# A change to a kernel

A Trainium2 kernel in Tile for eight cores. Each change is traced through the code before it is run; then its result is given, and at the end why.

## The reference

~~~python
import numpy as np
import jax
import jax.numpy as jnp
def _softmax(x, axis=-1):
    return jax.nn.softmax(x, axis=axis)
def _gelu(x):
    return jax.nn.gelu(x, approximate=True)
def _silu(x):
    return jax.nn.silu(x)
def _sigmoid(x):
    return jax.nn.sigmoid(x)
def _layernorm(x, axis=-1, eps=1e-05):
    m = jnp.mean(x, axis=axis, keepdims=True)
    v = jnp.var(x, axis=axis, keepdims=True)
    return (x - m) / jnp.sqrt(v + eps)
def _scatter_add(tgt, idx, src, axis=0):
    return tgt.at[idx].add(src)
def _segment_sum(src, seg, n):
    return jax.ops.segment_sum(src, seg, n)
kernel_name = 'mk_adaln_d1_jaxref_r8_377d10'
def setup_float32(seed: int=0):
    np.random.seed(seed)
    _w = jnp.asarray
    def _L0_attn_setup():
        import jax, jax.numpy as jnp
        import numpy as np
        B, T, C = (4, 512, 128)
        key = jax.random.key(0)
        x = jax.random.normal(key, (B, T, C), dtype=jnp.float32)
        return {'x': x}
    _L0_attn_in = _L0_attn_setup()
    def _L0_ffn_setup():
        import jax, jax.numpy as jnp
        import numpy as np
        B, SEQ, D, E, F = (4, 128, 128, 8, 512)
        CAPACITY = 2
        key = jax.random.key(0)
        ks = jax.random.split(key, 8)
        x = jax.random.normal(ks[0], (B, SEQ, D), jnp.float32)
        gate_weight = jax.random.normal(ks[1], (E, D), jnp.float32) * 0.006
        W1 = jax.random.normal(ks[2], (E, D, F), jnp.float32) * (1.0 / np.sqrt(D))
        b1 = jnp.zeros((E, F), jnp.float32)
        W2 = jax.random.normal(ks[3], (E, F, D), jnp.float32) * (1.0 / np.sqrt(F))
        b2 = jnp.zeros((E, D), jnp.float32)
        Ws1 = jax.random.normal(ks[4], (D, F), jnp.float32) * (1.0 / np.sqrt(D))
        bs1 = jnp.zeros((F,), jnp.float32)
        Ws2 = jax.random.normal(ks[5], (F, D), jnp.float32) * (1.0 / np.sqrt(F))
        bs2 = jnp.zeros((D,), jnp.float32)
        return {'x': x, 'gate_weight': gate_weight, 'W1': W1, 'b1': b1, 'W2': W2, 'b2': b2, 'Ws1': Ws1, 'bs1': bs1, 'Ws2': Ws2, 'bs2': bs2}
    _L0_ffn_in = _L0_ffn_setup()
    _L0_c = _w((lambda *s: np.random.randn(*s).astype(np.float32) * 0.05)(2, 128))
    _L0_wmod = _w((lambda *s: np.random.randn(*s).astype(np.float32) * 0.05)(128, 6 * 128) * 128 ** (-0.5))
    _d = {'L0_attn_x': _L0_attn_in['x'], 'L0_ffn_gate_weight': _L0_ffn_in['gate_weight'], 'L0_ffn_W1': _L0_ffn_in['W1'], 'L0_ffn_b1': _L0_ffn_in['b1'], 'L0_ffn_W2': _L0_ffn_in['W2'], 'L0_ffn_b2': _L0_ffn_in['b2'], 'L0_ffn_Ws1': _L0_ffn_in['Ws1'], 'L0_ffn_bs1': _L0_ffn_in['bs1'], 'L0_ffn_Ws2': _L0_ffn_in['Ws2'], 'L0_ffn_bs2': _L0_ffn_in['bs2'], 'L0_c': _L0_c, 'L0_wmod': _L0_wmod}
    _x0 = _d['L0_attn_x']
    _d['L0_attn_x'] = jax.random.normal(jax.random.fold_in(jax.random.key(0), 1), (2, 2048, 128), dtype=_x0.dtype)
    del _x0
    return _d
def reference_float32(L0_attn_x, L0_ffn_gate_weight, L0_ffn_W1, L0_ffn_b1, L0_ffn_W2, L0_ffn_b2, L0_ffn_Ws1, L0_ffn_bs1, L0_ffn_Ws2, L0_ffn_bs2, L0_c, L0_wmod):
    def _L0_attn_ref(x):
        import jax, jax.numpy as jnp
        import numpy as np
        B, T, C = (4, 512, 128)
        t = x.shape[1]
        tril = jnp.tril(jnp.ones((t, t), dtype=x.dtype))
        wei = jnp.where(tril == 0, -jnp.inf, jnp.zeros((t, t), dtype=x.dtype))
        wei = jax.nn.softmax(wei, axis=-1)
        out = jnp.einsum('ts,bsc->btc', wei, x)
        return out
    def _L0_ffn_ref(x, gate_weight, W1, b1, W2, b2, Ws1, bs1, Ws2, bs2):
        import jax, jax.numpy as jnp
        import numpy as np
        B, SEQ, D, E, F = (4, 128, 128, 8, 512)
        CAPACITY = 2
        Bb, s, Dd = x.shape
        Ee = gate_weight.shape[0]
        xf = x.reshape(-1, Dd)
        S = xf.shape[0]
        logits = xf @ gate_weight.T
        scores = jax.nn.softmax(logits, axis=-1).T
        k = S * CAPACITY
        vals, idx = jax.lax.top_k(scores.reshape(-1), k)
        eidx = idx // S
        tidx = idx % S
        gate = jnp.zeros((Ee, S), x.dtype).at[eidx, tidx].add(vals)
        h = jax.nn.gelu(jnp.einsum('sd,edf->esf', xf, W1) + b1[:, None, :], approximate=True)
        y = jnp.einsum('esf,efd->esd', h, W2) + b2[:, None, :]
        out = jnp.einsum('es,esd->sd', gate, y)
        shared = jax.nn.gelu(xf @ Ws1 + bs1, approximate=True) @ Ws2 + bs2
        out = out + shared
        return out.reshape(Bb, s, Dd)
    x = L0_attn_x
    mod = (_silu(L0_c) @ L0_wmod).reshape(L0_c.shape[0], 6, 1, -1)
    sa, ca, ga, sb, cb, gb = (mod[:, 0], mod[:, 1], mod[:, 2], mod[:, 3], mod[:, 4], mod[:, 5])
    ga = (2 * (ga >= 0) - 1) * jnp.maximum(jnp.abs(ga), 0.25)
    gb = (2 * (gb >= 0) - 1) * jnp.maximum(jnp.abs(gb), 0.25)
    h = _layernorm(x, axis=-1) * (1 + ca) + sa
    x = x + ga * _L0_attn_ref(h)
    h = _layernorm(x, axis=-1) * (1 + cb) + sb
    x = x + gb * _L0_ffn_ref(h, L0_ffn_gate_weight, L0_ffn_W1, L0_ffn_b1, L0_ffn_W2, L0_ffn_b2, L0_ffn_Ws1, L0_ffn_bs1, L0_ffn_Ws2, L0_ffn_bs2)
    return x
_drawn_inputs = setup_float32
def setup_float32(seed=0):
    import zlib
    import numpy as np
    out = dict(_drawn_inputs(seed))
    spreads = {'L0_ffn_b1': (0.0, 2.0),
     'L0_ffn_b2': (0.0, 0.8),
     'L0_ffn_bs1': (0.0, 0.515),
     'L0_ffn_bs2': (0.0, 0.34)}
    factors = {}
    for name, (base, spread) in spreads.items():
        noise = np.random.default_rng([zlib.crc32(name.encode()), seed]).standard_normal(out[name].shape)
        drawn = base * np.exp(spread * noise) if base else spread * noise
        out[name] = jnp.asarray(drawn.astype(out[name].dtype))
    for name, factor in factors.items():
        out[name] = (out[name] * factor).astype(out[name].dtype)
    return out
def setup_inputs():
    return {k: jnp.asarray(v).astype(jnp.bfloat16) for k, v in setup_float32(0).items()}
def reference(**inputs):
    out = reference_float32(**{k: v.astype(jnp.float32) for k, v in inputs.items()})
    return jax.tree.map(lambda v: v.astype(jnp.bfloat16), out)
~~~

## The kernel

This version passes the check below.

~~~python
import numpy as np
import ml_dtypes
from concourse import mybir
import concourse.bass as bass
AF = mybir.ActivationFunctionType
ALU = mybir.AluOpType
AX = mybir.AxisListType
F32 = mybir.dt.float32
BF = mybir.dt.bfloat16
I16 = mybir.dt.int16
T = 512
KTOP = 8192.0
D = 128
E = 8
ALPHA = 0.25
RG = [list(range(8))]
def input_shard_spec():
    return {
        "L0_attn_x": ("core_a", ("core_b", "hbm"), None),
        "L0_c": ("core_a", None),
    }
def _tables():
    bf = ml_dtypes.bfloat16
    p = np.arange(128)
    caus = np.zeros((8, 128, 8, 128), np.float32)
    pref = np.zeros((8, 33, 4, 128), np.float32)
    pref[:, 32] = 1.0
    for r in range(8):
        for j in range(4):
            inv = 1.0 / (512 * (r % 4) + 4 * p + j + 1.0)
            caus[r, :, j, :] = (p[:, None] <= p[None, :]) * inv[None, :]
            caus[r, :, 4 + j, :] = (p[:, None] < p[None, :]) * inv[None, :]
            for s in range(8):
                if s // 4 == r // 4 and s < r:
                    pref[r, s, j, :] = inv
    f32c = np.zeros((128, 196), np.float32)
    f32c[:, :128] = np.eye(128) - 1.0 / 128
    f32c[:, 128:160] = np.repeat(np.eye(32), 4, axis=0)
    f32c[:, 160:192] = np.repeat(np.arange(32)[:, None] > np.arange(32)[None, :], 4, axis=0)
    f32c[:, 192:196] = np.arange(128)[:, None] % 4 == np.arange(4)[None, :]
    cst = np.zeros((128, 520), np.uint16)
    cst[:, :392] = f32c.view(np.uint16)
    cst[:, 392:] = np.eye(128).astype(bf).view(np.uint16)
    return (caus.reshape(8, 128, 1024).astype(bf), pref.reshape(8, 33, 512).astype(bf), cst.view(bf))
def kernel(tc, ins, outs):
    nc = tc.nc
    ET = mybir.EngineType
    caus_np, pref_np, cst_np = _tables()
    caus_d = nc.inline_tensor(caus_np, "tab_caus")
    pref_d = nc.inline_tensor(pref_np, "tab_pref")
    cst_d = nc.inline_tensor(cst_np, "tab_cst")
    with tc.sbuf_pool(name="sb", bufs=1) as sb, tc.sbuf_pool(name="wk", bufs=4) as wk, \
            tc.psum_pool(name="psb", bufs=2) as psb, tc.psum_pool(name="psy", bufs=2) as psy, \
            tc.psum_pool(name="psa", bufs=1) as psa, tc.psum_pool(name="psm", bufs=1) as psm:
        slots = sb.tile([8, 128], BF, name="slots")
        hall = [sb.tile([128, 8, 32], F32, name=f"hall{k}") for k in range(2)]
        every = [sb.tile([128, 8, n * D], BF, name=f"every{k}") for k, n in enumerate((2, 2))]
        with tc.collective(replica_groups=RG, shared_outs=[t[:] for t in (slots, *hall, *every)], sems=6) as cc:
            with tc.manual_schedule(engines={ET.PE, ET.DVE, ET.Activation, ET.SP, ET.Pool}):
                _body(tc, cc, ins, outs, (caus_d, pref_d, cst_d), sb, wk, psb, psy, psa, psm, slots, hall, every)
class _Plan:
    LAT = {"PE": 0.2, "ACT": 0.15, "DVE": 0.13, "Pool": 0.15, "SP": 0.1}
    AHEAD = {"PE": 0.2, "ACT": 0.1, "DVE": 0.3, "Pool": 1.2, "SP": 0.0}
    def __init__(self):
        self.ops = {}
    def add(self, name, eng, dur, prio, fn, deps=(), t0=0.0, tail=0.0):
        assert name not in self.ops
        self.ops[name] = dict(eng=eng, dur=dur, prio=prio, fn=fn, deps=list(deps), t0=t0, tail=tail)
    def run(self):
        left, end, free, order = dict(self.ops), {}, {e: 0.0 for e in self.LAT}, []
        while left:
            best = None
            for eng in self.LAT:
                cand = []
                for n, o in left.items():
                    if o["eng"] == eng and all(d in end for d in o["deps"]):
                        r = o["t0"]
                        for d in o["deps"]:
                            p = self.ops[d]
                            same = p["eng"] == eng and eng in ("PE", "ACT", "Pool") and not p["tail"]
                            r = max(r, end[d] + p["tail"] + (0.0 if same else self.LAT[p["eng"]]))
                        cand.append((max(r, free[eng]), n, o))
                if not cand:
                    continue
                first = min(c[0] for c in cand)
                s, n, o = min((c for c in cand if c[0] <= first + (self.AHEAD[eng] if c[2]["prio"] < 0 else 0.0)),
                              key=lambda c: (c[2]["prio"], c[0]))
                if best is None or s < best[0]:
                    best = (s, n, o)
            s, n, o = best
            end[n] = s + o["dur"]
            free[o["eng"]] = end[n]
            order.append((s, len(order), n))
            del left[n]
        for s, _, n in sorted(order):
            self.ops[n]["fn"]()
        return order
def _after(tc, later, earlier):
    tc.add_manual_dep(later.ins, earlier.ins.name,
                      mybir.DependencyInfo(mybir.DependencyClass.Sync, mybir.DependencyReason.DATA),
                      reason="keep the DMA queues free for the exchange")
def _body(tc, cc, ins, outs, tabs, sb, wk, psb, psy, psa, psm, slots, hall, every):
    nc = tc.nc
    V, S, P, G = nc.vector, nc.scalar, nc.tensor, nc.gpsimd
    x, c, wmod = ins["L0_attn_x"], ins["L0_c"], ins["L0_wmod"]
    caus_d, pref_d, cst_d = tabs
    sem_x, sem_h0, sem_h1, *sem_o = cc.sems
    xt = sb.tile([128, 4, D], BF, name="xt")
    nc.sync.dma_start(out=xt[:], in_=x[0].rearrange("(p j) d -> p j d", j=4))
    cT = sb.tile([128, 1], BF, name="cT")
    nc.scalar.dma_start(out=cT[:], in_=c[:, :].rearrange("o d -> d o"))
    wm = sb.tile([128, 768], BF, name="wm")
    nc.sync.dma_start(out=wm[:], in_=wmod[:, :])
    b1 = sb.tile([128, 4, 512], BF, name="b1")
    G.memset(b1[:].rearrange("p e f -> p (e f)").bitcast(F32), 0.0)
    eps = sb.tile([128, 1], F32, name="eps")
    V.memset(eps[:], 1e-5)
    pre = sb.tile([128, 1], F32, name="pre")
    S.activation(out=pre[:], in_=eps[:], func=AF.Gelu_apprx_tanh)
    ones = sb.tile([128, 512], BF, name="ones")
    V.memset(ones[:], 1.0)
    tiny = sb.tile([128, 1], F32, name="tiny")
    V.memset(tiny[:], 1e-30)
    sg8 = sb.tile([33, 128], BF, name="sg8")
    V.memset(sg8[:], 0.0)
    gw = sb.tile([8, D], BF, name="gw")
    cst = sb.tile([128, 520], BF, name="cst")
    nc.sync.dma_start(out=cst[:], in_=cst_d[:, :])
    nc.sync.dma_start(out=gw[:], in_=ins["L0_ffn_gate_weight"][:, :])
    f32c = cst[:, 0:392].bitcast(F32)
    ident = cst[:, 392:520]
    w1 = [sb.tile([128, n, 512], BF, name=f"w1_{i}") for i, n in enumerate((1, 4, 2, 2))]
    w2 = [sb.tile([128, n, 4, D], BF, name=f"w2_{i}") for i, n in enumerate((1, 4, 4))]
    w1x = lambda e: w1[0][:, 0] if e == 0 else (w1[1][:, e - 1] if e < 5 else w1[2 + (e - 5) // 2][:, (e - 5) % 2])
    w2x = lambda e: w2[0][:, 0] if e == 0 else w2[1 + (e - 1) // 4][:, (e - 1) % 4]
    nc.sync.dma_start(out=w1[2][:], in_=ins["L0_ffn_W1"][4:6].rearrange("e d f -> d e f"))
    pid = nc.sync.partition_id()
    caus = sb.tile([128, 1024], BF, name="caus")
    nc.sync.dma_start(out=caus[:], in_=caus_d[bass.ds(pid, 1), :, :].rearrange("o p f -> (o p) f"))
    pref = sb.tile([33, 512], BF, name="pref")
    nc.sync.dma_start(out=pref[:], in_=pref_d[bass.ds(pid, 1), :, :].rearrange("o p f -> (o p) f"))
    nc.sync.dma_start(out=w1[3][:], in_=ins["L0_ffn_W1"][6:8].rearrange("e d f -> d e f"))
    G.dma_start(out=b1[0:1], in_=ins["L0_ffn_b1"][4:8, :].unsqueeze(0))
    b1t = sb.tile([128, 5, 4], BF, name="b1t")
    nc.scalar.dma_start(out=b1t[:, 0], in_=ins["L0_ffn_bs1"][:].rearrange("(p c) -> p c", c=4))
    nc.scalar.dma_start(out=b1t[:, 1:5], in_=ins["L0_ffn_b1"][0:4, :].rearrange("e (p c) -> p e c", c=4))
    b1c = sb.tile([128, 5, 4], F32, name="b1c")
    iot = sb.tile([128, 32, 4], I16, name="iot")
    G.iota(iot[:], pattern=[[1, 32], [0, 4]], base=0, channel_multiplier=0)
    b2 = sb.tile([33, D], BF, name="b2")
    G.memset(b2[:], 0.0)
    gT = sb.tile([33, 4, 128], BF, name="gT")
    G.memset(gT[:].rearrange("p j t -> p (j t)").bitcast(F32), 0.0)
    G.memset(gT[32:33], 1.0)
    ones32 = sb.tile([128, 128], BF, name="ones32")
    V.memset(ones32[:], 1.0 / (128 * ALPHA))
    onesf = sb.tile([32, 128], F32, name="onesf")
    V.memset(onesf[:], 1.0)
    acc = psa.tile([128, 4, D], F32, name="acc")
    for _ in range(5):
        P.matmul(acc[:], ones[:, 0:128], ones[:], start=True, stop=True)
    st1 = sb.tile([128, 4, 6], F32, name="st1")
    mv1 = sb.tile([128, 4, 2], F32, name="mv1")
    rs1 = sb.tile([128, 2, 4], F32, name="rs1")
    th = sb.tile([128, 1], F32, name="th")
    hc = sb.tile([128, 1], F32, name="hc")
    sil = sb.tile([128, 1], F32, name="sil")
    parts = sb.tile([128, 3], BF, name="parts")
    S.activation(out=th[:], in_=cT[:], func=AF.Tanh, scale=0.5)
    V.bn_stats(out=st1[:, 0], in_=xt[:, 0])
    V.tensor_scalar(out=hc[:], in0=cT[:], scalar1=0.5, scalar2=None, op0=ALU.mult)
    V.scalar_tensor_tensor(out=sil[:], in0=th[:], scalar=1.0, in1=hc[:], op0=ALU.add, op1=ALU.mult)
    V.bn_stats(out=st1[:, 1], in_=xt[:, 1])
    V.tensor_copy(out=parts[:, 0:1], in_=sil[:])
    V.bn_stats(out=st1[:, 2], in_=xt[:, 2])
    V.tensor_tensor(out=parts[:, 1:2], in0=sil[:], in1=parts[:, 0:1], op=ALU.subtract)
    rem = sb.tile([128, 1], F32, name="rem")
    V.tensor_tensor(out=rem[:], in0=sil[:], in1=parts[:, 0:1], op=ALU.subtract)
    V.bn_stats(out=st1[:, 3], in_=xt[:, 3])
    V.tensor_tensor(out=parts[:, 2:3], in0=rem[:], in1=parts[:, 1:2], op=ALU.subtract)
    for j in range(4):
        V.bn_aggr(out=mv1[:, j], in_=st1[:, j])
    S.activation(out=rs1[:, 0], in_=mv1[:, :, 1], func=AF.Sqrt, bias=eps[:], scale=1.0)
    modp = psy.tile([128, 512], F32, name="modp", tag="y")
    for k in range(2):
        P.matmul(modp[:, 0:384], parts[:, k:k + 1].broadcast_to([128, 128]), wm[:, 0:384], start=k == 0, stop=False,
                 skip_group_check=True)
    P.matmul(modp[:, 256:384], parts[:, 2:3].broadcast_to([128, 128]), wm[:, 256:384], start=False, stop=True,
             skip_group_check=True)
    colp = psm.tile([128, 512], F32, name="colp", tag="m")
    for i, base in enumerate((384, 512)):
        for k in range(3):
            P.matmul(colp[:, i:i + 1], wm[:, base:base + 128], parts[:, k:k + 1], start=k == 0, stop=k == 2)
    for k in range(3):
        P.matmul(colp[:, 256:384], parts[:, k:k + 1].broadcast_to([128, 128]), wm[:, 640:768], start=k == 0, stop=k == 2)
    gtp = psy.tile([128, 8], BF, name="gtp", tag="y")
    P.transpose(gtp[:], gw[:], ident[0:8, 0:8])
    gtc = sb.tile([128, 8], BF, name="gtc")
    S.activation(out=gtc[:], in_=gtp[:], func=AF.Copy)
    def gain(bank, name, dt):
        g2 = bank[:, 256:384]
        ab = sb.tile([128, 128], F32, name=name + "a")
        S.activation(out=ab[:], in_=g2, func=AF.Abs)
        sg = sb.tile([128, 128], F32, name=name + "s")
        S.activation(out=sg[:], in_=g2, func=AF.Sign, bias=tiny[:])
        g = sb.tile([128, 128], dt, name=name)
        return g, lambda: V.scalar_tensor_tensor(out=g[:], in0=ab[:], scalar=0.25, in1=sg[:], op0=ALU.max, op1=ALU.mult)
    gab, fa = gain(modp, "ga", F32)
    cols = sb.tile([128, 3], F32, name="cols")
    V.reciprocal(out=rs1[:, 1], in_=rs1[:, 0])
    xn = sb.tile([128, 4, D], BF, name="xn")
    totp = psy.tile([128, 512], F32, name="totp", tag="y")
    def xrow(j):
        V.tensor_scalar(out=xn[:, j], in0=xt[:, j], scalar1=mv1[:, j, 0:1], scalar2=rs1[:, 1, j:j + 1],
                        op0=ALU.subtract, op1=ALU.mult)
        P.matmul(totp[0:1, 0:128], ones[:, 0:1], xn[:, j], start=j == 0, stop=j == 3)
    w1t = sb.tile([128, 4, 512], BF, name="w1t")
    wps = [psb.tile([128, 2, 512], F32, name="wp", tag="big") for _ in range(2)]
    def trb(e):
        P.matmul(wps[(e - 5) // 2][:, (e - 5) % 2], ones32[:], b1[:, e - 5], start=True, stop=False)
    def tra(e):
        P.matmul(wps[(e - 5) // 2][:, (e - 5) % 2], A16[:], w1x(e), start=False, stop=True)
    def ev(e):
        S.activation(out=w1t[:, e - 5], in_=wps[(e - 5) // 2][:, (e - 5) % 2], func=AF.Copy)
    A16 = sb.tile([128, 128], BF, name="A16")
    trb(5)
    xrow(0)
    trb(6)
    V.tensor_scalar(out=cols[:, 0:1], in0=colp[:, 0:1], scalar1=1.0 / (128 * ALPHA), scalar2=None, op0=ALU.mult)
    V.tensor_scalar(out=cols[:, 1:2], in0=colp[:, 1:2], scalar1=1.0, scalar2=None, op0=ALU.add)
    V.tensor_copy(out=cols[:, 2:3], in_=colp[:, 0:1])
    S.activation(out=A16[:], in_=f32c[:, 0:128], func=AF.Identity, scale=cols[:, 1:2], bias=cols[:, 0:1])
    gbb, fb = gain(colp, "gb", BF)
    xrow(1)
    P.matmul(acc[:], ident, xt[:], start=True, stop=False, skip_group_check=True)
    xrow(2)
    fa()
    xrow(3)
    tra(5)
    Gr = sb.tile([128, 128], BF, name="Gr")
    V.scalar_tensor_tensor(out=Gr[:], in0=modp[:, 128:256], scalar=1.0, in1=gab[:], op0=ALU.add, op1=ALU.mult)
    xg = sb.tile([128, 4, D], BF, name="xg")
    spread_g = Gr[:].unsqueeze(1).broadcast_to([128, 2, 128])
    V.tensor_tensor(out=xg[:, 0:2], in0=xn[:, 0:2], in1=spread_g, op=ALU.mult)
    tot = sb.tile([1, 128], BF, name="tot")
    totc = S.activation(out=tot[:], in_=totp[0:1, 0:128], func=AF.Copy)
    cc.remote_dma_broadcast_einops(slots[:], tot[:], remote_sem=sem_x, repeat="R p f -> S (R p) f")
    V.tensor_tensor(out=xg[:, 2:4], in0=xn[:, 2:4], in1=spread_g, op=ALU.mult)
    V.tensor_tensor(out=sg8[32:33], in0=modp[32:33, 0:128], in1=gab[32:33], op=ALU.mult)
    ev(5)
    late = [nc.sync.dma_start(out=w1[0][:, 0], in_=ins["L0_ffn_Ws1"][:, :]),
            nc.sync.dma_start(out=w1[1][:], in_=ins["L0_ffn_W1"][0:4].rearrange("e d f -> d e f")),
            nc.sync.dma_start(out=w2[0][:, 0], in_=ins["L0_ffn_Ws2"][:, :].rearrange("(p c) d -> p c d", c=4)),
            nc.sync.dma_start(out=w2[1][:], in_=ins["L0_ffn_W2"][0:4].rearrange("e (p c) d -> p e c d", c=4)),
            nc.sync.dma_start(out=b2[0:8], in_=ins["L0_ffn_b2"][:, :]),
            nc.sync.dma_start(out=b2[32:33], in_=ins["L0_ffn_bs2"][:].unsqueeze(0)),
            nc.sync.dma_start(out=w2[2][:], in_=ins["L0_ffn_W2"][4:8].rearrange("e (p c) d -> p e c d", c=4))]
    for d in late:
        _after(tc, d, totc)
    for i in range(4):
        for j in range(4):
            m = j if i <= j else 4 + j
            P.matmul(acc[:, j], caus[:, m * 128:(m + 1) * 128], xg[:, i], start=False, stop=False, skip_group_check=True)
    fb()
    tra(6)
    ev(6)
    V.tensor_copy(out=b1c[:], in_=b1t[:])
    cc.wait_inc(sem_x, 16, acquire=[slots[:]])
    V.tensor_tensor(out=sg8[0:8], in0=slots[:], in1=Gr[0:8], op=ALU.mult)
    for j in range(4):
        P.matmul(acc[:, j], pref[:, j * 128:(j + 1) * 128], sg8[:], start=False, stop=True, skip_group_check=True)
    for e in (7, 8):
        trb(e)
        tra(e)
    st2 = sb.tile([128, 4, 6], F32, name="st2")
    mv2 = sb.tile([128, 4, 2], F32, name="mv2")
    rs2 = sb.tile([128, 2, 4], F32, name="rs2")
    z = sb.tile([128, 4, D], BF, name="z")
    zT = sb.tile([128, 4, 128], BF, name="zT")
    hT = sb.tile([128, 4, 128], BF, name="hT")
    zps = [psy.tile([128, 2, 128], BF, name="zp", tag="y") for _ in range(2)]
    for hf in (0, 2):
        for j in (hf, hf + 1):
            V.bn_stats(out=st2[:, j], in_=acc[:, j])
        for j in (hf, hf + 1):
            V.bn_aggr(out=mv2[:, j], in_=st2[:, j])
        S.activation(out=rs2[:, 0, hf:hf + 2], in_=mv2[:, hf:hf + 2, 1], func=AF.Sqrt, bias=eps[:], scale=1.0)
    V.reciprocal(out=rs2[:, 1, 0:2], in_=rs2[:, 0, 0:2])
    ev(7)
    ev(8)
    S.activation(out=pre[:], in_=eps[:], func=AF.Gelu_apprx_tanh)
    def zrow(j):
        V.tensor_scalar(out=z[:, j], in0=acc[:, j], scalar1=mv2[:, j, 0:1], scalar2=rs2[:, 1, j:j + 1],
                        op0=ALU.subtract, op1=ALU.mult)
        busy((5, 1, 1, 1)[j])
        P.transpose(zps[j // 2][:, j % 2], z[:, j], ident)
    warm = psb.tile([128, 2, 512], F32, name="warm", tag="big")
    def busy(n):
        for _ in range(n):
            P.matmul(warm[:, 0], ones[:, 0:128], ones[:], start=True, stop=True)
    def lift(hf):
        V.tensor_scalar(out=hT[:, 2 * hf:2 * hf + 2], in0=zps[hf][:], scalar1=cols[:, 1:2], scalar2=cols[:, 2:3],
                        op0=ALU.mult, op1=ALU.add)
    zrow(0)
    V.reciprocal(out=rs2[:, 1, 2:4], in_=rs2[:, 0, 2:4])
    zrow(1)
    zrow(2)
    zrow(3)
    busy(1)
    lift(0)
    lift(1)
    w2g = sb.tile([128, 9, 4, D], BF, name="w2g")
    b2g = sb.tile([33, D], BF, name="b2g")
    plan = _Plan()
    add = plan.add
    zTf = zT[:].rearrange("p j t -> p (j t)")
    hTf = hT[:].rearrange("p j t -> p (j t)")
    w1c = lambda e, ch: (w1x(e) if e < 5 else w1t[:, e - 5]).rearrange("d (p c) -> d c p", c=4)[:, ch]
    hp_, h_, yp_ = {}, {}, {}
    ys = sb.tile([128, 4, 4, D], BF, name="ys")
    accs = [sb.tile([128, D], F32, name=f"accs{j}") for j in range(4)]
    accb = {j: sb.tile([128, D], F32, name=f"accb{j}") for j in (2, 3)}
    o = sb.tile([128, 4, D], BF, name="o")
    gate = sb.tile([128, 4, 8], F32, name="gate")
    gate16 = sb.tile([128, 4, 8], BF, name="gate16")
    units = {10 + n: [(0, 5 + n), (1, 5 + n)] for n in range(4)}
    units.update({14 + n: [(2 + n // 2, 5 + 2 * (n % 2) + i) for i in range(2)] for n in range(4)})
    members = {4: [10, 11], 5: [12, 13], 6: [14, 15], 7: [16], 8: [17]}
    bank = {u: b for b, us in members.items() for u in us}
    KEPT = (0, 1, 2, 3)
    BY_POOL = (0, 1, 2)
    def upr(e, ch):
        if ch % 2 == 0:
            hp_[e, ch // 2] = psb.tile([128, 2, 512], F32, name="hr2", tag="big")
        P.matmul(hp_[e, ch // 2][:, ch % 2], w1c(e, ch), hTf, start=True, stop=True)
    def actr(e, ch):
        if ch == 0:
            h_[-e] = wk.tile([128, 4, 512], BF, name="hr", tag="hr", bufs=3)
        S.activation(out=h_[-e][:, ch], in_=hp_[e, ch // 2][:, ch % 2], func=AF.Gelu_apprx_tanh, bias=b1c[:, e, ch:ch + 1],
                     scale=1.0)
    def downr(e, j):
        if e and j == 0:
            yp_[e - 1] = psy.tile([128, 4, 128], F32, name="yp", tag="y")
        for ch in range(4):
            hid = h_[-e][:, ch, j * 128:j * 128 + 128]
            if e == 0:
                P.matmul(acc[:, j], hid, w2g[:, 0, ch], start=False, stop=True, skip_group_check=True)
            else:
                P.matmul(yp_[e - 1][:, j], hid, w2g[:, e, ch], start=ch == 0, stop=ch == 3)
    def up(u, part):
        if part == 0:
            hp_[u] = psb.tile([128, 2, 4, 128], F32, name="hp2", tag="big")
        (j0, e0), (j1, e1) = units[u]
        if e0 == e1:
            for ch in (2 * part, 2 * part + 1):
                P.matmul(hp_[u][:].rearrange("p a c t -> p (a c t)")[:, ch * 256:ch * 256 + 256], w1c(e0, ch),
                         zTf[:, j0 * 128:j0 * 128 + 256], start=True, stop=True)
        else:
            for ch in range(4):
                P.matmul(hp_[u][:, part, ch], w1c((e0, e1)[part], ch), zT[:, j0], start=True, stop=True)
    def act(u):
        h_[u] = wk.tile([128, 2, 4, 128], BF, name="h", tag="h")
        S.activation(out=h_[u][:], in_=hp_[u][:], func=AF.Gelu_apprx_tanh)
    def hidden(u, i, ch):
        if units[u][0][1] == units[u][1][1]:
            return h_[u][:].rearrange("p a c t -> p (a c t)")[:, ch * 256 + i * 128:ch * 256 + i * 128 + 128]
        return h_[u][:, i, ch]
    def down(u, i):
        j, e = units[u][i]
        b = bank[u]
        if b not in yp_:
            if b < 8:
                yp_[b] = (psm if b == 6 else psy).tile([128, 4, 128], F32, name="yp", tag="m" if b == 6 else "y")
            else:
                yp_[b] = psb.tile([128, 8, 128], F32, name="ypl", tag="big")
        n = members[b].index(u) * 2 + i
        for ch in range(4):
            P.matmul(yp_[b][:, n], hidden(u, i, ch), w2g[:, e, ch], start=ch == 0, stop=ch == 3)
    def gated(dst, j, e, src, first, last):
        if first == "acc":
            V.scalar_tensor_tensor(out=dst, in0=src, scalar=gate[:, j, e - 1:e], in1=acc[:, j], op0=ALU.mult, op1=ALU.add)
        elif first:
            V.tensor_scalar(out=dst, in0=src, scalar1=gate[:, j, e - 1:e], scalar2=None, op0=ALU.mult)
        else:
            V.scalar_tensor_tensor(out=o[:, j] if last else dst, in0=src, scalar=gate[:, j, e - 1:e],
                                   in1=dst, op0=ALU.mult, op1=ALU.add)
    def merge(j):
        V.tensor_tensor(out=o[:, j], in0=accs[j][:], in1=accb[j][:], op=ALU.add)
    def residual(j):
        V.tensor_tensor(out=accs[j][:], in0=accs[j][:], in1=acc[:, j], op=ALU.add)
    def pool_gate(b):
        g = gate[:, :, b:b + 1].broadcast_to([128, 4, 128])
        G.tensor_tensor(out=ys[:, b], in0=ys[:, b], in1=g, op=ALU.mult)
    def pool_add(b):
        P.matmul(acc[:], ident, ys[:, b], start=False, stop=True, skip_group_check=True)
    def keep(b, i):
        V.tensor_copy(out=ys[:, b, 2 * i:2 * i + 2], in_=yp_[b][:, 2 * i:2 * i + 2])
    def fold(e, eng):
        eng.tensor_tensor(out=w2g[:, e], in0=w2x(e), in1=gbb[:].unsqueeze(1).broadcast_to([128, 4, 128]), op=ALU.mult)
    def foldb():
        G.tensor_tensor(out=b2g[:], in0=b2[:], in1=gbb[0:33], op=ALU.mult)
    def share(k):
        j0, n = ((0, 2), (2, 1), (3, 1))[k]
        e = (every[0][:], every[1][:, :, 0:128], every[1][:, :, 128:256])[k]
        cc.remote_dma_broadcast_einops(e, o[:, j0:j0 + n].rearrange("p j d -> p (j d)"), remote_sem=sem_o[k],
                                       repeat="R p f -> S p R f")
    def store(k):
        for i in ((0,), (1, 2))[k]:
            cc.wait_inc(sem_o[i], 16, acquire=[every[k][:]])
        dst = outs[0][:, :, :].flatten_outer_dims().rearrange("(r p j) d -> p r (j d)", r=8, j=4)
        nc.sync.dma_start(out=dst[:, :, k * 256:k * 256 + 256], in_=every[k][:])
    lgp = psm.tile([128, 4, 8], F32, name="lgp", tag="m")
    for j in range(4):
        if j == 2:
            busy(1)
        P.matmul(lgp[:, j], hT[:, j], gtc[:], start=True, stop=True)
    mx = sb.tile([128, 4], F32, name="mx")
    sh = sb.tile([128, 4, 8], F32, name="sh")
    tnh = sb.tile([128, 4, 8], F32, name="tnh")
    den = sb.tile([128, 4, 8], F32, name="den")
    ex = sb.tile([128, 4, 8], F32, name="ex")
    sm = sb.tile([128, 2, 4], F32, name="sm")
    sc = sb.tile([128, 4, 8], F32, name="sc")
    bc = lambda ap: ap.unsqueeze(2).broadcast_to([128, 4, 8])
    spread = lambda a: a[:].rearrange("p (g c) -> p g c", c=4).unsqueeze(2).broadcast_to([128, 8, 32, 4])
    iota4 = iot[:].unsqueeze(1).broadcast_to([128, 8, 32, 4])
    last = [None]
    def chain(name, eng, dur, fn, tail=0.0):
        add(name, eng, dur, -1, fn, [last[0]] if last[0] else [], tail=tail, t0=0.1)
        last[0] = name
    chain("mx", "DVE", 0.1, lambda: V.tensor_reduce(out=mx[:], in_=lgp[:], axis=AX.X, op=ALU.max))
    chain("sh", "DVE", 0.1, lambda: V.tensor_tensor(out=sh[:], in0=lgp[:], in1=bc(mx[:]), op=ALU.subtract))
    chain("tnh", "ACT", 0.12, lambda: S.activation(out=tnh[:], in_=sh[:], func=AF.Tanh, scale=0.5))
    chain("den", "DVE", 0.09, lambda: V.tensor_scalar(out=den[:], in0=tnh[:], scalar1=-1.0, scalar2=1.0, op0=ALU.mult,
                                                      op1=ALU.add))
    chain("rden", "DVE", 0.27, lambda: V.reciprocal(out=den[:], in_=den[:]))
    chain("ex", "DVE", 0.1, lambda: V.scalar_tensor_tensor(out=ex[:], in0=tnh[:], scalar=1.0, in1=den[:], op0=ALU.add,
                                                           op1=ALU.mult))
    chain("sum", "DVE", 0.1, lambda: V.reduce_sum(out=sm[:, 0], in_=ex[:], axis=AX.X))
    chain("rsum", "DVE", 0.1, lambda: V.reciprocal(out=sm[:, 1], in_=sm[:, 0]))
    u64 = sb.tile([128, 4, 8], F32, name="u64")
    uf = u64[:].rearrange("p j e -> p (j e)")
    chain("u64", "DVE", 0.1, lambda: V.scalar_tensor_tensor(out=u64[:], in0=ex[:], scalar=64.0, in1=bc(sm[:, 1]), op0=ALU.mult,
                                                            op1=ALU.mult))
    small = lambda n, dt: sb.tile([128, 32], dt, name=n)
    a0, b0, a1, b1d, a1s = (small(n, I16) for n in ("a0", "b0", "a1", "b1d", "a1s"))
    f0, f1, f2, hi, w_ = (small(n, F32) for n in ("f0", "f1", "f2", "hi", "w_"))
    hot = [sb.tile([128, 8, 32, 4], BF, name=f"hot{k}") for k in range(4)]
    c32 = sb.tile([128, 1], F32, name="c32")
    c1 = sb.tile([128, 1], F32, name="c1")
    thr = sb.tile([128, 1], F32, name="thr")
    off = lambda name, dur, fn, dep: add(name, "DVE", dur, 0.5, fn, dep)
    sts = V.scalar_tensor_tensor
    chain("a0", "DVE", 0.09, lambda: V.tensor_scalar(out=a0[:], in0=uf, scalar1=-0.5, scalar2=31.0, op0=ALU.add, op1=ALU.min))
    chain("f0", "DVE", 0.1, lambda: V.tensor_tensor(out=f0[:], in0=uf, in1=a0[:], op=ALU.subtract))
    chain("hot0", "DVE", 0.6, lambda: V.tensor_tensor(out=hot[0][:], in0=spread(a0), in1=iota4, op=ALU.is_equal))
    chain("b0", "DVE", 0.09, lambda: V.tensor_scalar(out=b0[:], in0=f0[:], scalar1=32.0, scalar2=-0.5, op0=ALU.mult, op1=ALU.add))
    chain("hot1", "DVE", 0.6, lambda: V.tensor_tensor(out=hot[1][:], in0=spread(b0), in1=iota4, op=ALU.is_ge))
    off("f1", 0.1, lambda: sts(out=f1[:], in0=f0[:], scalar=32.0, in1=b0[:], op0=ALU.mult, op1=ALU.subtract), ["hot1"])
    off("hi", 0.1, lambda: sts(out=hi[:], in0=a0[:], scalar=32.0, in1=b0[:], op0=ALU.mult, op1=ALU.add), ["hot1"])
    off("a1", 0.09, lambda: V.tensor_scalar(out=a1[:], in0=f1[:], scalar1=31.0, scalar2=-0.5, op0=ALU.mult, op1=ALU.add), ["f1"])
    off("f2", 0.1, lambda: sts(out=f2[:], in0=f1[:], scalar=31.0, in1=a1[:], op0=ALU.mult, op1=ALU.subtract), ["a1"])
    off("w_", 0.1, lambda: sts(out=w_[:], in0=hi[:], scalar=32.0, in1=a1[:], op0=ALU.mult, op1=ALU.add), ["a1", "hi"])
    off("b1d", 0.09, lambda: V.tensor_scalar(out=b1d[:], in0=f2[:], scalar1=32.0, scalar2=-0.5, op0=ALU.mult, op1=ALU.add),
        ["f2"])
    off("hot3", 0.6, lambda: V.tensor_tensor(out=hot[3][:], in0=spread(b1d), in1=iota4, op=ALU.is_ge), ["b1d"])
    off("sc", 0.09, lambda: V.tensor_scalar(out=sc[:], in0=u64[:], scalar1=1.0 / 64, scalar2=None, op0=ALU.mult), ["hot1"])
    def rank(k, more=()):
        diag = sb.tile([128, 32, 4], F32, name=f"diag{k}")
        hist = sb.tile([128, 32], F32, name=f"hist{k}")
        hs = sb.tile([128, 32], F32, name=f"hs{k}")
        ge = sb.tile([32, 32], F32, name=f"ge{k}")
        na = sb.tile([32, 1], F32, name=f"na{k}")
        ps = {}
        sem = (sem_h0, sem_h1)[k]
        def count():
            ps["h"] = psm.tile([128, 32, 4], F32, name="hp", tag="m")
            for i in range(8):
                P.matmul(ps["h"][:], hot[2 * k][:, i], hot[2 * k + 1][:, i], start=i == 0, stop=i == 7)
        def cumul():
            ps["c"] = psm.tile([32, 32], F32, name="cp", tag="m")
            P.matmul(ps["c"][:], f32c[:, 128:160], hs[:], start=True, stop=False)
            P.matmul(ps["c"][:], f32c[:, 160:192], hs[:, 0:1].broadcast_to([128, 32]), start=False, stop=True)
        def cell():
            ps["n"] = psm.tile([128, 1], F32, name="np_", tag="m")
            P.matmul(ps["n"][:], onesf[:], na[:], start=True, stop=True)
        def send():
            cc.remote_dma_broadcast_einops(hall[k][:], hist[:], remote_sem=sem, repeat="R p f -> S p R f")
            cc.wait_inc(sem, 16, acquire=[hall[k][:]])
        chain(f"count{k}", "PE", 0.53, count)
        plan.ops[f"count{k}"]["deps"] += list(more)
        chain(f"diag{k}", "DVE", 0.2, lambda: V.tensor_tensor(
            out=diag[:], in0=ps["h"][:], in1=f32c[:, 192:196].unsqueeze(1).broadcast_to([128, 32, 4]), op=ALU.mult))
        chain(f"hist{k}", "DVE", 0.2, lambda: V.reduce_sum(out=hist[:], in_=diag[:], axis=AX.X))
        chain(f"send{k}", "Pool", 0.1, send, tail=0.8)
        chain(f"hs{k}", "DVE", 0.34, lambda: V.reduce_sum(out=hs[:], in_=hall[k][:].rearrange("a s b -> a b s"), axis=AX.X))
        chain(f"cumul{k}", "PE", 0.24, cumul)
        chain(f"ge{k}", "DVE", 0.1, lambda: V.tensor_scalar(out=ge[:], in0=ps["c"][:], scalar1=KTOP, scalar2=None,
                                                            op0=ALU.is_ge, op1=ALU.add, accum_out=na[:]))
        chain(f"cell{k}", "PE", 0.24, cell)
        return ps
    ps0 = rank(0)
    chain("c32", "DVE", 0.07, lambda: V.tensor_scalar(out=c32[:], in0=ps0["n"][:], scalar1=-1.0, scalar2=32.0, op0=ALU.add,
                                                      op1=ALU.mult))
    chain("a1s", "DVE", 0.15, lambda: V.tensor_scalar(out=a1s[:], in0=w_[:], scalar1=c32[:], scalar2=31.0, op0=ALU.subtract,
                                                      op1=ALU.min))
    chain("hot2", "DVE", 0.6, lambda: V.tensor_tensor(out=hot[2][:], in0=spread(a1s), in1=iota4, op=ALU.is_equal))
    plan.ops["a1s"]["deps"].append("w_")
    ps1 = rank(1, ["hot3"])
    off("c1", 0.07, lambda: V.tensor_scalar(out=c1[:], in0=c32[:], scalar1=1.0 / 1024, scalar2=-1.0 / (32 * 992), op0=ALU.mult,
                                            op1=ALU.add), ["c32"])
    chain("thr", "DVE", 0.07, lambda: V.tensor_scalar(out=thr[:], in0=ps1["n"][:], scalar1=1.0 / (32 * 992), scalar2=c1[:],
                                                      op0=ALU.mult, op1=ALU.add))
    plan.ops["thr"]["deps"] += ["c1", "sc"]
    chain("gate", "DVE", 0.16, lambda: sts(out=gate[:], in0=u64[:], scalar=thr[:], in1=sc[:], op0=ALU.is_ge, op1=ALU.mult))
    chain("gate16", "DVE", 0.09, lambda: V.tensor_copy(out=gate16[:], in_=gate[:]))
    gTp_ = {}
    def gturn():
        gTp_[0] = psm.tile([8, 4, 128], BF, name="gTp", tag="m")
        for j in range(4):
            P.transpose(gTp_[0][:, j], gate16[:, j], ident)
    def bias_e():
        for j in range(4):
            P.matmul(acc[:, j], gT[:, j], b2g[:], start=False, stop=True, skip_group_check=True)
    chain("gturn", "PE", 0.3, gturn)
    chain("gTc", "DVE", 0.33, lambda: V.tensor_copy(out=gT[0:8], in_=gTp_[0][:]))
    chain("bias_e", "PE", 0.3, bias_e)
    for e in range(9):
        add(f"fold{e}", "Pool", 1.107, e, lambda e=e: fold(e, G))
        if e == 4:
            add("foldb", "Pool", 0.38, 4.5, foldb)
    for e in range(5):
        for ch in range(4):
            n = 2 * e + ch // 2
            dep = [f"actr{(n - 2) // 2}{2 * ((n - 2) % 2) + 1}"] if n >= 2 else []
            add(f"upr{e}{ch}", "PE", 0.262, n, lambda e=e, ch=ch: upr(e, ch), dep + ([f"upr{e}{ch - 1}"] if ch % 2 else []))
            add(f"actr{e}{ch}", "ACT", 0.571, n, lambda e=e, ch=ch: actr(e, ch),
                [f"upr{e}{ch}"] + ([f"downr{e - 3}3"] if e >= 3 and ch == 0 else []))
        for j in range(4):
            dep = [f"actr{e}{ch}" for ch in range(4)] + [f"fold{e}"] + ([f"downr{e}{j - 1}"] if j else [])
            if e >= 3 and j == 0:
                dep += [f"keep{e - 3}0", f"keep{e - 3}1"]
            add(f"downr{e}{j}", "PE", 0.265, 2 * e + 4.5, lambda e=e, j=j: downr(e, j), dep)
    for hf in range(2):
        add(f"zt{hf}", "DVE", 0.33, 0.6, lambda hf=hf: V.tensor_scalar(
            out=zT[:, 2 * hf:2 * hf + 2], in0=zps[hf][:], scalar1=ALPHA, scalar2=None, op0=ALU.add), t0=1.5)
        plan.ops["downr10"]["deps"].append(f"zt{hf}")
    big = ["actr41", "actr43"]
    for u in range(10, 18):
        for part in range(2):
            add(f"up{u}{part}", "PE", 0.262, u, lambda u=u, part=part: up(u, part), [f"up{u}0"] if part else big[-2:-1])
        add(f"act{u}", "ACT", 0.904, u, lambda u=u: act(u), [f"up{u}1"])
        big.append(f"act{u}")
        b = bank[u]
        for i in range(2):
            j, e = units[u][i]
            dep = [f"act{u}", f"fold{e}"] + ([f"down{u}0"] if i else [])
            dep += {4: ["keep20", "keep21"], 5: ["keep30", "keep31"], 6: ["gTc"], 7: ["free4"], 8: ["act16", "up171"]}[b]
            add(f"down{u}{i}", "PE", 0.265, u + 2.5, lambda u=u, i=i: down(u, i), dep)
    left = {j: [] for j in range(4)}
    pooled = []
    for b in KEPT:
        for i in range(2):
            add(f"keep{b}{i}", "DVE", 0.33, 1, lambda b=b, i=i: keep(b, i), [f"downr{b + 1}3"])
        if b in BY_POOL:
            add(f"pg{b}", "Pool", 1.0, 20 + b, lambda b=b: pool_gate(b), [f"keep{b}0", f"keep{b}1", "gate"])
            add(f"pa{b}", "PE", 0.27, 7, lambda b=b: pool_add(b), [f"pg{b}"])
            pooled.append(f"pa{b}")
        else:
            for j in range(4):
                left[j].append((b + 1, b, j, [f"keep{b}{j // 2}"]))
    for b, us in members.items():
        for m, u in enumerate(us):
            for i in range(2):
                j, e = units[u][i]
                left[j].append((e, b, 2 * m + i, [f"down{us[-1]}1"]))
        add(f"free{b}", "DVE", 0.0, 2 + b, lambda: None, [f"g{j}_{e}" for u in us for j, e in units[u]])
    prev = {}
    for j, row in left.items():
        pb = None
        whole = ["bias_e", f"downr0{j}"] + pooled
        for n, (e, b, pos, dep) in enumerate(row):
            if j < 2 and n == len(row) - 3:
                add(f"res{j}", "DVE", 0.23, 1.8 + b, lambda j=j: residual(j), [prev[j]] + whole)
                prev[j] = f"res{j}"
            side = j >= 2 and e in (4, 6, 8)
            before = pb if side else prev.get(j)
            first = "acc" if side and pb is None else not side and j not in prev
            add(f"g{j}_{e}", "DVE", 0.263, 2 + b + (3 if j >= 2 and b in KEPT else 0),
                lambda j=j, e=e, b=b, pos=pos, n=n, k=len(row), side=side, first=first: gated(
                (accb if side else accs)[j][:], j, e, ys[:, b, pos] if b in KEPT else yp_[b][:, pos], first,
                j < 2 and n == k - 1), dep + ([before] if before else ["gate"]) + (whole if first == "acc" else []))
            if side:
                pb = f"g{j}_{e}"
            else:
                prev[j] = f"g{j}_{e}"
        if j >= 2:
            add(f"mrg{j}", "DVE", 0.2, 1.5 + b, lambda j=j: merge(j), [prev[j], pb])
            prev[j] = f"mrg{j}"
    for k, js in enumerate(((0, 1), (2,), (3,))):
        add(f"share{k}", "Pool", 0.1, -1, lambda k=k: share(k), [prev[j] for j in js])
    add("store0", "SP", 0.1, 0, lambda: store(0), ["share0"])
    add("store1", "SP", 0.1, 0, lambda: store(1), ["share1", "share2"])
    plan.run()
~~~

## The check

Each version is built for the chip and then run in the instruction-level simulator with its race detector on. The run must end, and the outputs must be finite and agree with the reference within bounds. A version can fail by a data race, a semaphore race, a deadlock, NaN or inf, wrong values, a read of memory that it has not written, or a refusal by the build. The simulator fills memory that was never written with NaN and refuses most reads of bytes that still belong to an earlier tile. Tile gives a tile its slot at its first write; tiles of one tag take their slots in the order in which the code first writes them, while other ready work may be reordered; a deadlock over slots is found when the kernel is built. The race detector takes semaphore waits and drains, with what follows from them, as order. Queue order serves between TensorE's matmuls and transposes, except in the row-tile case below; on another engine it does not order a compute instruction's write after an earlier compute instruction's read, whatever the distance. It also counts as data races, when nothing orders them, two engines on one PSUM bank and 32-partition quadrant, reads included; two matmuls from different row tiles of one tiling mode into one bank and quadrant; and two Pool instructions in which different Q7 cores both read or both write the same 16 partitions, the cores being counted from each operand's start partition. A wait on an engine's compute instruction covers its earlier compute instructions. Most reads of SBUF or PSUM bytes last written under another tensor's name are refused, padding included.

## Change 1, to the kernel above

~~~diff
--- before.py
+++ after.py
@@ -338,15 +338,15 @@
             h_[-e] = wk.tile([128, 4, 512], BF, name="hr", tag="hr", bufs=3)
         S.activation(out=h_[-e][:, ch], in_=hp_[e, ch // 2][:, ch % 2], func=AF.Gelu_apprx_tanh, bias=b1c[:, e, ch:ch + 1],
                      scale=1.0)
-    def downr(e, j):
-        if e and j == 0:
+    def downr(e, ch):
+        if e and ch == 0:
             yp_[e - 1] = psy.tile([128, 4, 128], F32, name="yp", tag="y")
-        for ch in range(4):
+        for j in range(4):
             hid = h_[-e][:, ch, j * 128:j * 128 + 128]
             if e == 0:
                 P.matmul(acc[:, j], hid, w2g[:, 0, ch], start=False, stop=True, skip_group_check=True)
             else:
-                P.matmul(yp_[e - 1][:, j], hid, w2g[:, e, ch], start=ch == 0, stop=ch == 3)
+                P.matmul(yp_[e - 1][:, j], hid, w2g[:, e, ch], start=ch == 0, stop=ch == 3, skip_group_check=True)
     def up(u, part):
         if part == 0:
             hp_[u] = psb.tile([128, 2, 4, 128], F32, name="hp2", tag="big")
@@ -536,11 +536,11 @@
             add(f"upr{e}{ch}", "PE", 0.262, n, lambda e=e, ch=ch: upr(e, ch), dep + ([f"upr{e}{ch - 1}"] if ch % 2 else []))
             add(f"actr{e}{ch}", "ACT", 0.571, n, lambda e=e, ch=ch: actr(e, ch),
                 [f"upr{e}{ch}"] + ([f"downr{e - 3}3"] if e >= 3 and ch == 0 else []))
-        for j in range(4):
-            dep = [f"actr{e}{ch}" for ch in range(4)] + [f"fold{e}"] + ([f"downr{e}{j - 1}"] if j else [])
-            if e >= 3 and j == 0:
+        for ch in range(4):
+            dep = [f"actr{e}{ch}", f"fold{e}"] + ([f"downr{e}{ch - 1}"] if ch else [])
+            if e >= 3 and ch == 0:
                 dep += [f"keep{e - 3}0", f"keep{e - 3}1"]
-            add(f"downr{e}{j}", "PE", 0.265, 2 * e + 4.5, lambda e=e, j=j: downr(e, j), dep)
+            add(f"downr{e}{ch}", "PE", 0.265, 2 * e + ch / 2 + 2.2, lambda e=e, ch=ch: downr(e, ch), dep)
     for hf in range(2):
         add(f"zt{hf}", "DVE", 0.33, 0.6, lambda hf=hf: V.tensor_scalar(
             out=zT[:, 2 * hf:2 * hf + 2], in0=zps[hf][:], scalar1=ALPHA, scalar2=None, op0=ALU.add), t0=1.5)
@@ -578,7 +578,7 @@
     prev = {}
     for j, row in left.items():
         pb = None
-        whole = ["bias_e", f"downr0{j}"] + pooled
+        whole = ["bias_e", "downr03"] + pooled
         for n, (e, b, pos, dep) in enumerate(row):
             if j < 2 and n == len(row) - 3:
                 add(f"res{j}", "DVE", 0.23, 1.8 + b, lambda j=j: residual(j), [prev[j]] + whole)
~~~

### Trace

1. The diff, hunk by hunk.
 - Hunk 1, `downr`: the second argument becomes the hidden chunk `ch`. The loop inside now runs over `j`, the token group. The tile `yp` (pool `psy`, tag "y", bufs 2, `[128, 4, 128]` F32) is made at `ch == 0`. The expert matmul gains `skip_group_check=True`. For `e == 0` the target is still `acc`.
 - Hunk 2, the plan: `downr{e}{ch}` depends on `actr{e}{ch}`, `fold{e}` and the previous chunk. The `keep` dependency for `e >= 3` moves to `ch == 0`. The priority becomes `2 * e + ch / 2 + 2.2`.
 - Hunk 3: `whole` names `downr03` in place of `downr0{j}`. No semaphore or shape changes.

2. Operand ranges. `hid = h_[-e][:, ch, j * 128:j * 128 + 128]` reads the same 16 slices per expert, and `w2g[:, e, ch]` is the same weight. The first trip (ch=0) uses j=0..3 with hidden columns 0..511; the last (ch=3) does the same with the fourth chunk. All 16 pairs occur once, so operands and engines stay legal. Coverage is complete.

3. Does a chunk get read before it is written? `downr{e}{ch}` needs `actr{e}{ch}`, whose line `S.activation(out=h_[-e][:, ch], ...)` writes exactly the chunk read. While PE reads chunk 0, ScalarE may write chunk 1 of the same `hr` tile at other bytes, which is SBUF and so carries no bank rule. `w2g[:, e]` comes from `fold{e}`, kept as a dependency. `h_[-e]` is set at `actr{e}0`, which is emitted before `downr{e}0`. Closed by the new `dep` list.

4. Reuse of `hr`, bufs 3. `actr30` writes the fourth tile, which takes the slot of expert 0. Its dependency is `downr03`. Under the new meaning this is the fourth chunk, chained through `downr02`, `downr01` and `downr00`, so every read of that tile is emitted first. For `e=4`, `downr13` serves in the same way. Closed.

5. Slots of tag "y". The two `zp` tiles hold the slots until the plan. `yp_[0]`, made in `downr10`, needs `zt0` and `zt1`; the line `plan.ops["downr10"]["deps"].append(f"zt{hf}")` still finds that name, and `downr10` is still where the tile is first written. `yp_[1]` comes with `downr20`. `yp_[2]`, at `downr30`, needs `keep00` and `keep01`, which need `downr13`. `yp_[3]`, at `downr40`, needs `keep10` and `keep11`, which need `downr23`. Could bank 4 be first written before `yp_[3]`? `down100` needs `act10`, which follows `up100`, which has `actr43` or `actr41` in front of it, whereas `downr40` needs only `actr40`, `fold4` and two keeps. Bank 4 also needs `keep20` and `keep21`, hence `downr33`. The priorities (10.2 for `downr40`, 12.5 for `down100`) put `downr40` first once both are ready. No cycle shows over slots.

6. Readers of `acc`. For `e == 0` every chunk now touches all four column groups, so any group is final only after `downr03`. Hunk 3 names exactly that operation, and both `residual(j)` and the first `gated` call with `"acc"` take `whole`. Tile also tracks the accesses to `acc` itself. As for the bits of that bank, `P.matmul(acc[:], ident, xt[:], start=True, ...)` writes all 512 columns and sets them all. Every later matmul there has `start=False`, so the chunk order is free. The shared expert closes without loss.

7. Readers of `yp`. `keep(b, i)` depends on `downr{b + 1}3`, which is now the last chunk for all four `j`. VectorE therefore reads after all 16 matmuls. No bank collision between PE and VectorE follows.

8. Do the four groups in one `yp` tile survive the new order? The tile is 4 * 128 * 4 = 2048 bytes per partition: one whole bank, with j=0 on columns 0..127, j=1 on 128..255, j=2 on 256..383 and j=3 on 384..511. Each output has 128 partitions, so all four quadrants are written. Per the Trainium skill's PSUM page, a matmul with `first_mm` clears the written-bits of the whole 2 KiB bank in those quadrants, not merely those of its own columns, and leaves the data alone.

9. The first trip for e=1, `ch == 0`, where every matmul has `start=ch == 0` true:
 - j=0: clear all, write columns 0..127, bits set on 0..127.
 - j=1: clear all again, write 128..255, bits set only there.
 - j=2: clear all, bits set only on 256..383.
 - j=3: clear all, bits set only on 384..511.
 The data of all four is in place, but only the bits of j=3 stand.

10. The second trip, `ch == 1`, `start` false. j=0 meets clear bits, so it overwrites: the chunk-0 partial sum of columns 0..127 is replaced and the bits are set. j=1 and j=2 do the same. j=3 meets set bits and adds. At `ch == 2` and `ch == 3` all bits are set, so all four add. The final values are chunks 1+2+3 for j=0, 1, 2 and chunks 0+1+2+3 for j=3.

11. Was the older order free of this? There `j` was outside, so each group finished its four chunks before the next `start=True`. A later clear touched only the bits of a finished group, and its data stayed readable. The new order opens four groups at once in one bank, the case for which the same page says that the partial sum is overwritten and no error is raised. The simulator follows the written-bits, so the loss appears there as well.

12. Would the builder or the simulator object first? The added `skip_group_check=True` on the expert matmul switches off the simulator's group check for this line, as the passing code does for `acc`. Nothing printed refuses the instruction otherwise. All data involved are finite, every column of the bank is written before `keep` reads it, and PE order covers write after write. So neither NaN nor an unwritten read arises.

13. How large is the loss? It affects experts 1 to 4 (`KEPT` banks 0..3) for tokens with j=0, 1, 2, three quarters of them. Each loses 128 of 512 hidden units. The biases `L0_ffn_b1` have spread 2.0, so the hidden values are large: roughly 0.75 is missing per element of an expert output near 1.5. With gates near 1/8, about two chosen experts per token and `gb` at least 0.25 in size, the output moves by roughly 0.02 to 0.03 on typical affected elements. That is systematic and above bf16 rounding noise. The exact bounds are not printed, which leaves a small chance that this is tolerated.

14. Weighing: dependencies, slots and the `acc` readers close. The certain fault, on every schedule, is the repeated `start=True` over one shared bank, which drops the first chunk for three token groups of four experts. The forecast is a run that ends with finite but wrong values.

Verdict before the run: it gives wrong values (chance of passing: 5 in 100).

### Result

The version gave wrong values.

~~~text
AssertionError: relative error 2.378553e-02 > 2e-2
assert 0.023785533290951854 < 0.02
~~~

## Trying a fix

Steps 8 to 10 found this fault. The message's relative error 2.378553e-02, against the bound 2e-2, is the lost chunk 0 of j=0, 1, 2 in experts 1 to 4, from `start=ch == 0`. A repair must let only the bank's first matmul, ch=0 with j=0, clear the bits.

~~~diff
--- before.py
+++ after.py
@@ -347,5 +347,6 @@
                 P.matmul(acc[:, j], hid, w2g[:, 0, ch], start=False, stop=True, skip_group_check=True)
             else:
-                P.matmul(yp_[e - 1][:, j], hid, w2g[:, e, ch], start=ch == 0, stop=ch == 3, skip_group_check=True)
+                P.matmul(yp_[e - 1][:, j], hid, w2g[:, e, ch], start=ch == 0 and j == 0, stop=ch == 3,
+                         skip_group_check=True)
     def up(u, part):
         if part == 0:
~~~

The matmul of j=0 at ch=0 clears the bank's bits. Those of j=1, 2, 3 find clear bits on their own columns and overwrite, so no old data enters; the twelve later matmuls all add. This rests on TensorE keeping the written order, which queue order gives. Slots, dependencies and counts stay as in the run that reached the comparison. The small remaining risk is another value error hidden under the first. Chance of passing: 95 in 100.

The patched version passed the check.

The run confirms that the patched version agrees with the reference within the bounds; it was not run on a chip. The patch cures the fault: the bank's bits are cleared once per `yp` tile, and the chunk-outer order, the per-chunk dependencies and the changed `whole` list all stay. It adds no order and gives up no overlap. It is not the only possible repair, as the try's "must" suggests: finishing each group before the next `start=True`, as the old order did, also avoids the fault. The pass does not prove any hunk of change 1 by itself.

## Why change 1 failed

The rule that decides the case is on the Trainium skill's PSUM page: a matmul with `first_mm` clears the written-bits, not the data, of the whole 2 KiB bank on the quadrants it writes. Before the change each group was complete when the next clear came.

A chip would give wrong values as well: the page reports this overwrite as measured on trn2, with no error raised.

The trace in hindsight. Steps 8 to 10 decided it and hold, following the bits through the first chunks. Step 13 rested on a guess at the size of the loss and at a bound that was not printed. The message showed that the margin was narrow; it does not check the per-element figures of that step. The dependency, slot and `acc` changes of steps 3 to 7 are kept in the patched version, which passes in the simulator; that supports them together, without testing any of them alone.

To carry over. When a loop interchange opens several accumulation groups in one PSUM bank, list which matmuls carry `start=True` and replay the bank-wide clear of the written-bits. No matmul of another group may carry it in that bank and quadrant between the first and the last matmul of a group; once a group is complete, a later clear leaves its data alone.
